# A change to a kernel

A Trainium2 kernel in Tile. Each change is traced through the code before it is run; then its result is given, and at the end why.

## The inputs

From the reference program:

~~~python
kernel_name = 'mk_adj_preln_d4_adj_64_105c52'
~~~

The reference program's inputs, by name, type and shape:

~~~text
x: float32 [3327, 64]
adj: float32 [3327, 3327]
L0_gnn_att_W: float32 [128, 1]
L0_gnn_att_b: float32 [1]
L1_gnn_weight: float32 [64, 64]
L1_gnn_bias: float32 [64]
L2_gnn_W_gat: float32 [64, 64]
L2_gnn_a_gat: float32 [128, 1]
L2_gnn_w_ih_e: float32 [192, 128]
L2_gnn_w_hh_e: float32 [192, 64]
L2_gnn_b_ih_e: float32 [192]
L2_gnn_b_hh_e: float32 [192]
L2_gnn_w_ih_n: float32 [192, 64]
L2_gnn_w_hh_n: float32 [192, 64]
L2_gnn_b_ih_n: float32 [192]
L2_gnn_b_hh_n: float32 [192]
L3_gnn_r: float32 [1]
L3_gnn_w_att: float32 [128, 1]
L3_gnn_b_att: float32 [1]
~~~

## The kernel

This version passes the check below. Parts that the changes do not touch are left out, as marked.

~~~python
import math
from contextlib import ExitStack
import concourse.bass as bass
import concourse.tile as tile
from concourse import mybir
from concourse.masks import make_identity
from concourse._compat import with_exitstack
F32 = mybir.dt.float32
BF = mybir.dt.bfloat16
F8 = mybir.dt.float8e4
AF = mybir.ActivationFunctionType
OP = mybir.AluOpType
AX = mybir.AxisListType
PSUM = bass.MemoryType.PSUM
N = 3327
P = 128
T = 26
NP = T * P
D = 64
BK = 416
LN2 = math.log(2.0)
MIN_NORM = 1e-15
CLIP = 1.0 - 1e-7
# ... lines 24 to 29 stand in the diff
    nc = tc.nc
    V, G, A, PE = nc.vector, nc.gpsimd, nc.scalar, nc.tensor
    const = ctx.enter_context(tc.tile_pool(name="const", bufs=1))
    ident = const.tile([P, P], F32, name="ident")
    make_identity(nc, ident)
    offdiag = const.tile([P, P], F32, name="offdiag")
    V.tensor_scalar(offdiag, ident, -1.0, 1.0, op0=OP.mult, op1=OP.add)
    ones_bf = const.tile([P, P], BF, name="ones_bf")
    V.memset(ones_bf, 1.0)
    def column(value, name):
        t = const.tile([P, 1], F32, name=name)
        V.memset(t, value)
        return t
    one_c = column(1.0, "one_c")
    tiny_c = column(1e-19, "tiny_c")
    nodes = const.tile([P, T], F32, name="nodes")
    V.memset(nodes, 1.0)
    G.affine_select(out=nodes, in_=nodes, pattern=[[-P, T]], compare_op=OP.is_gt, fill=0.0,
# ... lines 48 to 56 stand in the diff
    with nc.allow_non_contiguous_dma(reason="the diagonal"):
        nc.scalar.dma_start(dcol, bass.AP(tensor=adjT.tensor, offset=adjT.offset,
                                          ap=[[NP + 1, P], [P * (NP + 1), T], [1, 1]]))
    def wide(t, n=D):
        return t[:, :, None].to_broadcast([P, T, n])
    def bcast_rows(dram, n=1):
        return bass.AP(tensor=dram.tensor, offset=dram.offset, ap=[[0, P], [1, n]])
    def sqrt_(pool, src, name):
        s0 = pool.tile(list(src.shape), F32, name=name)
        rc = pool.tile(list(src.shape), F32, name=name + "_r")
        A.activation(s0, src, AF.Sqrt)
        V.reciprocal(rc, s0)
        V.tensor_mul(rc, rc, src)
        V.tensor_add(s0, s0, rc)
        V.tensor_scalar(s0, s0, 0.5, None, op0=OP.mult)
        return s0
    def norm_relu(pool, h, dst=None):
        s = pool.tile([P, T], F32, name="ln_s")
        V.reduce_sum(s, X, axis=AX.X)
        V.tensor_scalar(s, s, 1.0 / D, None, op0=OP.mult)
        V.tensor_sub(h, X, wide(s))
# ... lines 78 to 80 left out
        V.reduce_sum(v, sq, axis=AX.X)
        V.tensor_scalar(v, v, 1.0 / D, LN_EPS, op0=OP.mult, op1=OP.add)
        sd = sqrt_(pool, v, "ln_sd")
        V.reciprocal(sd, sd)
        V.tensor_mul(h, h, wide(sd))
        if dst is not None:
            h = h.rearrange("p (o k) d -> p o k d", o=2)
        V.tensor_scalar(h if dst is None else dst, h, 0.0, None, op0=OP.max)
    def to_columns(psum, dst, src, rows, post=None):
        for t0 in range(0, T, 4):
            n = min(4, T - t0)
            pt = psum.tile([P, 4 * P], F32, name="pt")
            for k in range(n):
                PE.transpose(pt[:rows, k * P:(k + 1) * P], src[:, t0 + k, :], ident)
            A.activation(dst[:, t0 * P:(t0 + n) * P], pt[:rows, :n * P], AF.Copy)
    def to_rows(psum, src, rows, use):
        per = 512 // rows
        for t0 in range(0, T, per):
            n = min(per, T - t0)
            pt = psum.tile([P, 512], F32, name="pt")
            for k in range(n):
                PE.transpose(pt[:, k * rows:(k + 1) * rows], src[:, (t0 + k) * P:(t0 + k + 1) * P],
                             ident[:rows, :rows])
            use(t0, n, pt[:, :n * rows].rearrange("p (t d) -> p t d", d=rows))
    def split3(pool, src, name):
# ... lines 106 to 108 left out
        for k in range(3):
# ... lines 110 to 113 left out
            parts.append(part)
        return parts
    def drop_diagonal(a, b, c0, w):
        lo, hi = max(b * P, c0), min((b + 1) * P, c0 + w)
        if lo < hi:
            s = a[:, lo - c0:hi - c0]
            G.tensor_tensor(s, s, offdiag[:, lo - b * P:hi - b * P], op=OP.mult,
                            **({"saturate": False} if a.dtype == F8 else {}))
    def move(tp, hs, x2, m, s, q, r, min_norm2, um, maxn2, isqc):
        def dot(a, b_, name):
            prod = tp.tile([P, T, D], F32, name="prod", bufs=2)
            V.tensor_mul(prod, a, b_)
            o = tp.tile([P, T], F32, name=name)
            V.reduce_sum(o, prod, axis=AX.X)
            return o
        def axpby(a, xx, b_, yy, name):
            o = tp.tile([P, T, D], F32, name=name)
            o2 = tp.tile([P, T, D], F32, name="prod", bufs=2)
            V.tensor_mul(o, xx, wide(a))
            V.tensor_mul(o2, yy, wide(b_))
            V.tensor_add(o, o, o2)
            return o
        ca = dot(hs, m, "ca")
        V.scalar_tensor_tensor(ca, ca, 2.0, s, op0=OP.mult, op1=OP.subtract)
        if q is not None:
            V.tensor_sub(ca, ca, q)
        bx = tp.tile([P, T], F32, name="bx")
        V.tensor_scalar(bx, x2, -1.0, 1.0, op0=OP.mult, op1=OP.add)
        vv = axpby(ca, hs, bx, m, "vv")
        f = tp.tile([P, T], F32, name="f")
        V.tensor_scalar(f, bx, MIN_NORM, None, op0=OP.max)
        th = tp.tile([P, T], F32, name="th")
        if r is None:
            V.tensor_mul(vv, vv, wide(f))
            p2 = dot(vv, vv, "p2")
            by = tp.tile([P, T], F32, name="by")
            V.tensor_scalar(by, p2, -1.0, 1.0, op0=OP.mult, op1=OP.add)
            g = tp.tile([P, T], F32, name="g")
            V.tensor_scalar(g, by, MIN_NORM, None, op0=OP.max)
            V.reciprocal(g, g)
            t = tp.tile([P, T], F32, name="t")
            V.tensor_scalar(t, x2, min_norm2, None, op0=OP.max)
            t = sqrt_(tp, t, "ts")
            V.tensor_mul(t, t, g)
            V.tensor_scalar(t, t, 1e-4, None, op0=OP.max)
            A.activation(th, t, AF.Tanh)
            V.reciprocal(t, t)
            V.tensor_mul(th, th, t)
            V.tensor_mul(th, th, g)
            second = tp.tile([P, T, D], F32, name="second")
            V.tensor_mul(second, hs, wide(th))
            point, p2, bp = vv, p2, by
        else:
            t = dot(vv, vv, "t")
            V.tensor_scalar(t, t, 1e-8, None, op0=OP.max)
            t = sqrt_(tp, t, "ts")
            V.reciprocal(f, f)
            V.scalar_tensor_tensor(t, f, um, t, op0=OP.mult, op1=OP.max)
            A.activation(th, t, AF.Tanh)
            V.reciprocal(t, t)
            V.tensor_mul(th, th, t)
            V.tensor_mul(vv, vv, wide(th))
            point, second, p2, bp = hs, vv, x2, bx
        y2 = dot(second, second, "y2")
        xy = dot(point, second, "xy")
        V.tensor_scalar(xy, xy, 2.0, 1.0, op0=OP.mult, op1=OP.add)
        a1 = tp.tile([P, T], F32, name="a1")
        V.tensor_add(a1, xy, y2)
        res = axpby(a1, point, bp, second, "res")
        V.tensor_mul(y2, y2, p2)
        V.tensor_add(y2, y2, xy)
        V.tensor_scalar(y2, y2, MIN_NORM, None, op0=OP.max)
        V.reciprocal(y2, y2)
        V.tensor_mul(res, res, wide(y2))
        n2 = dot(res, res, "n2")
        V.tensor_scalar(n2, n2, maxn2, None, op0=OP.max)
        n2 = sqrt_(tp, n2, "ns")
        V.reciprocal(n2, n2)
        V.tensor_scalar(n2, n2, 1.0 - 0.004, 1.0, op0=OP.mult, op1=OP.min)
        if isqc is not None:
            V.tensor_scalar(n2, n2, isqc, None, op0=OP.mult)
        V.tensor_mul(res, res, wide(n2))
        V.tensor_add(X, X, res)
    def hyperbolic_series(att, b_att, r, min_norm, min_norm2, ok, masks=None):
        W = 512
# ... lines 199 to 206 stand in the diff
            XT = pers.tile([P, NP], F32, name="XT")
            ET = pers.tile([D, NP], BF, name="ET")
            FT = pers.tile([D, NP], BF, name="FT")
# ... lines 210 to 218 stand in the diff
                bcol = tp.tile([P, 1], F32, name="bcol")
                nc.scalar.dma_start(bcol, bcast_rows(b_att))
                E = tp.tile([P, T, D], F32, name="E")
# ... lines 222 to 228 stand in the diff
                                base=-9, channel_multiplier=1)
                V.tensor_copy(pick, pick32)
                def both(t, k, n):
                    return t.rearrange("p t (g c) -> p t g c", g=2)[:, :, :, k:k + n]
                def twice(t):
                    return t[:, :, None, :].to_broadcast([P, T, 2, t.shape[-1]])
                def parts3(x_, name):
                    o = tp.tile([P, T, 3], F32, name=name)
                    lo = tp.tile([P, T], F32, name=name + "_r")
                    pb = tp.tile([P, T], BF, name=name + "_b")
                    for k in range(3):
                        V.tensor_copy(pb, x_ if k == 0 else lo)
                        V.tensor_copy(o[:, :, k], pb)
                        if k < 2:
                            V.tensor_sub(lo, x_ if k == 0 else lo, o[:, :, k])
                    return o
                H = tp.tile([P, T, D], F32, name="H")
                norm_relu(tp, H)
# ... lines 247 to 269 stand in the diff
                V.scalar_tensor_tensor(good, x2, X2_MIN, nodes, op0=OP.is_ge, op1=OP.mult)
                V.reduce_sum(ok, good, axis=AX.X)
                V.tensor_scalar(ia, x2, 1.0, None, op0=OP.subtract)
# ... lines 273 to 289 stand in the diff
                    V.tensor_copy(both(E, k, src.shape[-1]), twice(src))
                G.memset(both(E, 6, 3), 1.0)
                for k, src in ((0, p0), (3, hm0), (5, h0)):
# ... lines 293 to 315 stand in the diff
                    V.tensor_mul(sq, H, wlr[:, k, None, :].to_broadcast([P, T, D]))
                    V.reduce_sum(o, sq, axis=AX.X)
                    V.tensor_mul(o, o, z)
                V.tensor_scalar(right, right, bcol, None, op0=OP.add)
                pl = parts3(left, "pl")
                V.tensor_copy(F[:, :, 9:12], pl)
# ... lines 322 to 332 stand in the diff
                    V.tensor_copy(leftB[:, :n], Ll[:, 0, :n])
                    for b2 in range(T // 2):
                        if masks is None:
                            adj = wk.tile([P, 2, W], F32, name="adj", bufs=4)[:, :, :n]
                            nc.sync.dma_start(adj, adjT[2 * b2 * P:(2 * b2 + 2) * P, cs]
                                              .rearrange("(s p) i -> p s i", p=P))
                            for s in range(2):
                                drop_diagonal(adj[:, s, :], 2 * b2 + s, c0, n)
                        else:
                            adj = masks[b2][:, :, cs]
                        sig = wk.tile([P, 2, W], F32, name="sig")[:, :, :n]
                        for s in range(2):
                            A.activation(sig[:, s, :], leftB[:, :n], AF.Sigmoid,
# ... lines 346 to 359 stand in the diff
                        w = wk.tile([P, 2, W], F32, name="w")[:, :, :n]
# ... lines 361 to 393 stand in the diff
            pers = st.enter_context(tc.tile_pool(name="hy", bufs=1))
            rows = pers.tile([P, T, D + 2], F32, name="rows")
            LdT = pers.tile([D + 2, NP], F32, name="LdT")
            L2T = pers.tile([D + 2, NP], F32, name="L2T")
            RT = pers.tile([D + 2, NP], F32, name="RT")
            leftB = pers.tile([P, NP], F32, name="leftB")
            accT = pers.tile([D + 2, NP], F32, name="accT")
            right = pers.tile([P, T], F32, name="right")
            floor = pers.tile([P, 1], F32, name="floor")
            um = pers.tile([P, 1], F32, name="um")
            maxn2 = pers.tile([P, 1], F32, name="maxn2")
            lns = pers.tile([P, 1], F32, name="lns")
            lnb = pers.tile([P, 1], F32, name="lnb")
            isqc = None
            hs = rows[:, :, :D]
            x2 = rows[:, :, D]
            with tc.tile_pool(name="hyp", bufs=1) as tp, tc.tile_pool(name="hyps", bufs=2, space=PSUM) as ps:
                w_l = tp.tile([D, 1], F32, name="w_l")
                w_r = tp.tile([D, 1], F32, name="w_r")
# ... lines 413 to 418 left out
                H = tp.tile([P, T, D], F32, name="H")
                norm_relu(tp, H)
                sq = tp.tile([P, T, D], F32, name="sq")
                V.tensor_mul(sq, H, H)
                V.reduce_sum(x2, sq, axis=AX.X)
                V.memset(floor, 1e-7)
                V.memset(maxn2, min_norm2)
                if r is None:
                    V.memset(um, min_norm)
                    V.memset(lns, 1.0)
                    V.memset(lnb, 0.0)
                    V.tensor_copy(hs, H)
                else:
# ... lines 432 to 434 left out
                    V.reciprocal(cc, cc)
                    sqc = sqrt_(tp, cc, "sqc")
                    isqc = pers.tile([P, 1], F32, name="isqc")
                    V.reciprocal(isqc, sqc)
                    V.tensor_scalar(um, sqc, min_norm, None, op0=OP.mult)
                    V.tensor_mul(lns, cc, sqc)
                    V.tensor_scalar(lns, lns, 1.0, None, op0=OP.max)
                    V.reciprocal(lns, lns)
                    A.activation(lnb, lns, AF.Ln)
                    V.tensor_scalar(lnb, lnb, 0.5, None, op0=OP.mult)
                    V.tensor_scalar(maxn2, cc, min_norm2, None, op0=OP.mult)
                    V.tensor_max(floor, floor, maxn2)
                    V.tensor_scalar(hs, H, sqc, None, op0=OP.mult)
                    V.tensor_scalar(x2, x2, cc, None, op0=OP.mult)
                V.memset(rows[:, :, D + 1:], 1.0)
                rows2 = tp.tile([P, T, D + 2], F32, name="rows2")
                V.tensor_copy(rows2[:, :, :D], hs)
                V.memset(rows2[:, :, D:D + 1], 1.0)
                V.tensor_copy(rows2[:, :, D + 1], x2)
                z = tp.tile([P, T], F32, name="z")
                V.tensor_scalar(z, x2, floor, None, op0=OP.max)
                z = sqrt_(tp, z, "zs")
                zc = tp.tile([P, T], F32, name="zc")
                v = tp.tile([P, T], F32, name="zv")
                lu = tp.tile([P, T], F32, name="zlu")
                lv = tp.tile([P, T], F32, name="zlv")
                V.tensor_scalar(zc, z, CLIP, None, op0=OP.min)
                V.tensor_scalar(v, zc, -1.0, 1.0, op0=OP.mult, op1=OP.add)
                A.activation(lu, zc, AF.Ln, bias=one_c)
                A.activation(lv, v, AF.Ln)
                V.scalar_tensor_tensor(v, zc, 1.0, v, op0=OP.add, op1=OP.subtract)
                V.scalar_tensor_tensor(v, zc, 2.0, v, op0=OP.mult, op1=OP.subtract)
                V.tensor_sub(lu, lu, lv)
                V.tensor_add(lu, lu, v)
                V.reciprocal(z, z)
                V.scalar_tensor_tensor(z, lu, 0.5, z, op0=OP.mult, op1=OP.mult)
                xt = tp.tile([P, T, D], F32, name="xt")
                V.tensor_mul(xt, H, wide(z))
                to_columns(ps, LdT, rows, D + 2)
# ... lines 474 to 487 left out
                V.tensor_scalar(right, pr, bcol, None, op0=OP.add)
            with tc.tile_pool(name="hyadj", bufs=3) as ap, tc.tile_pool(name="hyw", bufs=2) as wk, \
                    tc.tile_pool(name="hyps", bufs=3, space=PSUM) as ps, \
                    tc.tile_pool(name="hyacc", bufs=1, space=PSUM) as pa, \
                    tc.manual_schedule(engines={mybir.EngineType.Activation}):
                for c in range(NP // W):
                    c0 = c * W
                    acc = [pa.tile([D + 2, BK], F32, name=f"acc{h}") for h in range(2)]
                    for b2 in range(T // 2):
                        adj = ap.tile([P, 2, W], F32, name="adj")
                        nc.sync.dma_start(adj, adjT[2 * b2 * P:(2 * b2 + 2) * P, c0:c0 + W]
                                          .rearrange("(s p) i -> p s i", p=P))
                        sig = wk.tile([P, 2, W], F32, name="sig")
                        for s in range(2):
                            b = 2 * b2 + s
                            drop_diagonal(adj[:, s, :], b, c0, W)
                            A.activation(sig[:, s, :], leftB[:, c0:c0 + W], AF.Sigmoid,
                                         bias=right[:, b:b + 1])
                        A.preload_act_table_set("natural_log_exp_and_others")
                        G.tensor_tensor(adj, adj, sig, op=OP.mult)
                        pair = []
                        for s in range(2):
                            b = 2 * b2 + s
                            dm = wk.tile([P, W], F32, name="dm")
                            df = wk.tile([P, W], F32, name="df")
                            for h in range(2):
                                cs = slice(c0 + h * BK, c0 + (h + 1) * BK)
                                hc = slice(h * BK, (h + 1) * BK)
# ... lines 516 to 519 left out
                                V.tensor_scalar(dm[:, hc], den, MIN_NORM, None, op0=OP.max)
                                V.scalar_tensor_tensor(df[:, hc], dm[:, hc], floor, dd,
                                                       op0=OP.mult, op1=OP.max)
                            p = wk.tile([P, W], F32, name="p")
                            G.tensor_tensor(p, dm, df, op=OP.mult)
                            y = wk.tile([P, W], F32, name="y")
                            A.activation(y, p, AF.Ln, bias=tiny_c, scale=lns)
                            A.activation(y, y, AF.Exp, bias=lnb, scale=-0.5)
                            q = wk.tile([P, W], F32, name="q")
                            A.activation(q, y, AF.Square)
                            G.tensor_tensor(q, q, p, op=OP.mult)
                            V.scalar_tensor_tensor(y, q, 3.0, y, op0=OP.subtract, op1=OP.mult)
                            z = wk.tile([P, W], F32, name="z")
                            V.tensor_mul(z, df, y)
                            V.tensor_scalar(z, z, -0.5, CLIP, op0=OP.mult, op1=OP.min)
                            v = wk.tile([P, W], F32, name="v")
                            V.tensor_scalar(v, z, -1.0, 1.0, op0=OP.mult, op1=OP.add)
                            pair.append((y, z, v))
                        A.preload_act_table_set("natural_log")
                        for s, (y, z, v) in enumerate(pair):
                            b = 2 * b2 + s
                            lu = wk.tile([P, W], F32, name="lu")
                            lv = wk.tile([P, W], F32, name="lv")
                            A.activation(lu, z, AF.Ln, bias=one_c)
                            A.activation(lv, v, AF.Ln)
                            V.scalar_tensor_tensor(v, z, 1.0, v, op0=OP.add, op1=OP.subtract)
                            V.scalar_tensor_tensor(v, z, 2.0, v, op0=OP.mult, op1=OP.subtract)
                            G.tensor_tensor(lu, lu, lv, op=OP.subtract)
                            G.tensor_tensor(lu, lu, v, op=OP.add)
                            V.tensor_mul(lu, lu, y)
                            w = wk.tile([P, W], F32, name="w")
                            V.scalar_tensor_tensor(w, lu, -0.25, adj[:, s, :], op0=OP.mult, op1=OP.mult)
                            for h in range(2):
                                PE.matmul(acc[h], rows[:, b, :], w[:, h * BK:(h + 1) * BK],
                                          start=(b == 0), stop=(b == T - 1))
                    for h in range(2):
                        A.activation(accT[:, c0 + h * BK:c0 + (h + 1) * BK], acc[h], AF.Copy)
            with tc.tile_pool(name="hye", bufs=1) as tp, tc.tile_pool(name="hyps", bufs=2, space=PSUM) as ps:
                M = tp.tile([P, T, D + 2], F32, name="M")
                to_rows(ps, accT, D + 2,
                        lambda t0, n, src: V.tensor_copy(M[:, t0:t0 + n, :], src))
                move(tp, hs, x2, M[:, :, :D], M[:, :, D + 1], M[:, :, D], r, min_norm2, um, maxn2, isqc)
    def decay_sum():
        W = 4 * BK
        K = 128.0
        with ExitStack() as st:
            pers = st.enter_context(tc.tile_pool(name="dc", bufs=1))
            outT = pers.tile([D, NP], F32, name="outT")
            after = pers.tile([P, P], BF, name="after")
            ebias = pers.tile([P, 1], F32, name="ebias")
            V.memset(ebias, -K * LN2)
            bias = pers.tile([D, 1], F32, name="bias")
            nc.scalar.dma_start(bias, bias1)
            with tc.tile_pool(name="dcp", bufs=1) as tp, tc.tile_pool(name="dcps", bufs=2, space=PSUM) as ps:
                tri = tp.tile([P, P], F32, name="tri")
                V.memset(tri, 1.0)
                G.affine_select(out=tri, in_=tri, pattern=[[-1, P]], compare_op=OP.is_gt, fill=0.0,
                                base=0, channel_multiplier=1)
                V.scalar_tensor_tensor(after, ident, -K, tri, op0=OP.mult, op1=OP.add)
                wt = tp.tile([D, D], F32, name="wt")
                nc.sync.dma_start(wt, w1)
                H = tp.tile([P, T, D], F32, name="H")
                norm_relu(tp, H)
                hT = tp.tile([D, NP], F32, name="hT")
                to_columns(ps, hT, H, D)
# ... lines 585 to 593 left out
            with tc.tile_pool(name="dcadj", bufs=4) as ap, tc.tile_pool(name="dcw", bufs=3) as wk, \
                    tc.tile_pool(name="dcps", bufs=2, space=PSUM) as ps, \
                    tc.tile_pool(name="dcacc", bufs=1, space=PSUM) as pa:
                for c in range(NP // W):
                    c0 = c * W
                    acc = [pa.tile([D, BK], F32, name=f"acc{h}") for h in range(4)]
                    S = None
                    for b in range(T - 1, -1, -1):
                        adj = ap.tile([P, W], F32, name="adj")
                        nc.sync.dma_start(adj, adjT[b * P:(b + 1) * P, c0:c0 + W])
                        mask = wk.tile([P, W], BF, name="mask")
                        V.tensor_scalar(mask, adj, 0.0, None, op0=OP.not_equal)
                        for g in range(2):
                            rk = ps.tile([P, 2, 512], F32, name="rk")
                            for h in range(2):
                                cs = slice((2 * g + h) * BK, (2 * g + h + 1) * BK)
                                PE.matmul(rk[:, h, :BK], after, mask[:, cs], start=True, stop=(S is None))
                                if S is not None:
                                    PE.matmul(rk[:, h, :BK], ones_bf, S[:, cs], start=False, stop=True)
                            e = wk.tile([P, 2, BK], F32, name="e")
                            A.activation(e, rk[:, :, :BK], AF.Exp, scale=-LN2, bias=ebias)
                            w = wk.tile([P, 2, BK], BF, name="w")
                            V.scalar_tensor_tensor(w, rk[:, :, :BK], 100.0 - K, e, op0=OP.is_lt, op1=OP.mult)
                            for h in range(2):
                                for k in range(3):
                                    PE.matmul(acc[2 * g + h], parts[k][:, b, :], w[:, h, :],
                                              start=(b == T - 1 and k == 0), stop=(b == 0 and k == 2))
                        if b:
                            S2 = wk.tile([P, W], BF, name="S")
                            if S is None:
                                G.tensor_copy(S2, mask)
                            else:
                                G.tensor_tensor(S2, S, mask, op=OP.add)
                            S = S2
                    for h in range(4):
                        A.activation(outT[:, c0 + h * BK:c0 + (h + 1) * BK], acc[h], AF.Identity, bias=bias)
            with tc.tile_pool(name="dcps", bufs=2, space=PSUM) as ps:
                to_rows(ps, outT, D, lambda t0, n, src: V.tensor_add(
                    X[:, t0:t0 + n, :], X[:, t0:t0 + n, :], src))
    def signed_gat():
        W = 2 * BK
        with ExitStack() as st:
            pers = st.enter_context(tc.tile_pool(name="gt", bufs=1))
            H = pers.tile([P, T, D], F32, name="H")
            hT = pers.tile([D, NP], F32, name="hT")
            ns = pers.tile([P, NP], F32, name="ns")
# ... lines 640 to 657 left out
            V.tensor_copy(swap[:, :D], ident[:, D:])
            V.tensor_copy(swap[:, D:], ident[:, :D])
            gru = {}
            for k, wi, wh, bi, bh, rows_ in (("e", wih_e, whh_e, bih_e, bhh_e, 2 * D),
# ... lines 662 to 665 left out
                bht = pers.tile([D, 3], F32, name="bh" + k)
# ... lines 667 to 670 left out
                nc.scalar.dma_start(bht, bh)
                V.tensor_add(brz, bit, bht)
                gru[k] = wit, wht, bit, bht, brz
            with tc.tile_pool(name="gtp", bufs=1) as tp, tc.tile_pool(name="gtps", bufs=2, space=PSUM) as ps:
                norm_relu(tp, H)
                to_columns(ps, hT, H, D)
                parts = split3(pers, H, "h3")
            with tc.tile_pool(name="gtadj", bufs=3) as ap, tc.tile_pool(name="gtw", bufs=3) as wk, \
                    tc.tile_pool(name="gtacc", bufs=1, space=PSUM) as pa:
                for c in range(NP // W):
                    c0 = c * W
                    pn, pc, pv = ([pa.tile([P, BK], F32, name=f"{n}{h}") for h in range(2)]
                                  for n in ("pn", "pc", "pv"))
                    for b in range(T):
# ... lines 685 to 688 left out
                        for k, (op, sign) in enumerate(((OP.is_gt, 1.0), (OP.is_lt, -1.0))):
                            mk = wk.tile([P, W], BF, name=f"mask{k}")
                            V.tensor_scalar(mk, adj, 0.0, None, op0=op)
                            masks.append(mk)
                            vl = wk.tile([P, W], F32, name=f"value{k}")
                            A.activation(vl, adj, AF.Relu, scale=sign)
                            values.append(vl)
                        for h in range(2):
                            cs = slice(h * BK, (h + 1) * BK)
                            first, last = b == 0, b == T - 1
                            for k in range(2):
                                o = slice(k * D, (k + 1) * D)
# ... lines 701 to 704 left out
                                PE.matmul(pv[h][o, :], H[:, b, :], values[k][:, cs], start=first, stop=last)
                    for h in range(2):
                        cs = slice(c0 + h * BK, c0 + (h + 1) * BK)
                        A.activation(ns[:, cs], pn[h], AF.Copy)
                        V.tensor_copy(cnt[:, cs], pc[h])
                        A.activation(val[:, cs], pv[h], AF.Copy)
            esT = pers.tile([D, NP], F32, name="esT")
            oT = pers.tile([D, NP], F32, name="oT")
            with tc.tile_pool(name="gte", bufs=2) as tp, tc.tile_pool(name="gtps", bufs=1, space=PSUM) as ps:
                for k in range(NP // BK):
                    cs = slice(k * BK, (k + 1) * BK)
                    def mm(lhsT, rhs, name, rows_=P):
# ... lines 717 to 719 left out
                        A.activation(t, o, AF.Copy)
                        return t
                    hp = mm(bd, ns[:, cs], "hp")
                    e1 = mm(a12, hp, "e1")
                    e2 = mm(swap, e1, "e2")
                    c1 = cnt[:, cs]
                    c2 = mm(swap, c1, "c2")
# ... lines 727 to 733 left out
                    for e in (e1, e2):
                        V.tensor_sub(e, e, mx)
                        A.activation(e, e, AF.Exp)
# ... lines 737 to 740 left out
                    V.reciprocal(mx, mx)
# ... lines 742 to 745 left out
                    A.activation(esT[:, cs], po, AF.Copy)
            with tc.tile_pool(name="gte", bufs=2) as tp, tc.tile_pool(name="gtps", bufs=2, space=PSUM) as ps:
                for k in range(NP // BK):
                    cs = slice(k * BK, (k + 1) * BK)
                    outs = []
                    for g, xin in (("e", ns[:, cs]), ("n", esT[:, cs])):
# ... lines 752 to 754 left out
                        for i, nm in enumerate(("pr", "pz")):
# ... lines 756 to 759 left out
                            A.activation(sg, pg, AF.Sigmoid, bias=brz[:, i:i + 1])
                            gate.append(sg)
# ... lines 762 to 766 left out
                        V.scalar_tensor_tensor(nn, ph, bht[:, 2:3], gate[0], op0=OP.add, op1=OP.mult)
                        V.tensor_add(nn, nn, pi)
                        A.activation(nn, nn, AF.Tanh, bias=bit[:, 2:3])
# ... lines 770 to 773 left out
                        outs.append(o)
                    V.tensor_add(oT[:, cs], outs[0], outs[1])
            with tc.tile_pool(name="gte", bufs=2) as tp, tc.tile_pool(name="gtps", bufs=2, space=PSUM) as ps:
                def use(t0, n, src):
                    o = tp.tile([P, 8, D], F32, name="o")
                    V.tensor_mul(o[:, :n, :], src, dcol[:, t0:t0 + n, None].to_broadcast([P, n, D]))
                    V.tensor_add(X[:, t0:t0 + n, :], X[:, t0:t0 + n, :], o[:, :n, :])
                to_rows(ps, oT, D, use)
    def to_pairs(psum, dst, src):
        for t0 in range(0, T // 2, 4):
            n = min(4, T // 2 - t0)
            pt = psum.tile([P, 4 * P], F32, name="pt")
            for k in range(n):
                t = t0 + k
                PE.transpose(pt[:, k * P:(k + 1) * P], src[:, t, :, :].rearrange("p o d -> p (o d)"), ident)
            A.activation(dst[:, t0 * P:(t0 + n) * P], pt[:, :n * P], AF.Copy)
    def from_pairs(psum, src, use):
        for t0 in range(0, T // 2, 4):
            n = min(4, T // 2 - t0)
            pt = psum.tile([P, 4, 2, D], F32, name="pt")
            for k in range(n):
                PE.transpose(pt[:, k, :, :], src[:, (t0 + k) * P:(t0 + k + 1) * P], ident)
            use(t0, n, pt[:, :n, :, :].rearrange("p t h d -> p h t d"))
    def plain_decay(masks, ok):
        W = NP // 4
        K = 200.0
        with ExitStack() as st:
            pers = st.enter_context(tc.tile_pool(name="pd", bufs=1))
            outP = pers.tile([P, 2 * W], F32, name="outP")
            after = pers.tile([P, P], BF, name="after")
# ... lines 804 to 807 left out
            bias = pers.tile([P, 1], F32, name="bias")
            nc.scalar.dma_start(bias[:D], bias1)
            nc.scalar.dma_start(bias[D:], bias1)
            with tc.tile_pool(name="pdp", bufs=1) as tp, tc.tile_pool(name="pdps", bufs=2, space=PSUM) as ps:
                tri = tp.tile([P, P], F32, name="tri")
                V.memset(tri, 1.0)
                G.affine_select(out=tri, in_=tri, pattern=[[-1, P]], compare_op=OP.is_gt, fill=0.0,
                                base=0, channel_multiplier=1)
                V.scalar_tensor_tensor(after, ident, -K, tri, op0=OP.mult, op1=OP.add)
# ... lines 817 to 819 left out
                H = tp.tile([P, T, D], F32, name="H")
# ... lines 821 to 832 left out
            with tc.tile_pool(name="pdw", bufs=3) as wk, tc.tile_pool(name="pdacc", bufs=1, space=PSUM) as pa:
                for c in range(2):
                    acc = [pa.tile([P, BK], F32, name=f"acc{h}") for h in range(2)]
# ... lines 836 to 870 left out
            with tc.tile_pool(name="pdps", bufs=2, space=PSUM) as ps:
                from_pairs(ps, outP, lambda t0, n, src: V.tensor_add(
                    X2[:, :, t0:t0 + n, :], X2[:, :, t0:t0 + n, :], src))
    def plain_gat(masks):
        HP = NP // 2
        C = HP // BK
        C2 = T // 2
        with ExitStack() as st:
            pers = st.enter_context(tc.tile_pool(name="pg", bufs=1))
            H = pers.tile([P, T // 2, 2, D], F32, name="H")
# ... lines 881 to 903 left out
            with tc.tile_pool(name="pgp", bufs=1) as tp, tc.tile_pool(name="pgps", bufs=2, space=PSUM) as ps:
# ... lines 905 to 907 left out
            with tc.tile_pool(name="pgacc", bufs=1, space=PSUM) as pa:
                acc = [pa.tile([P, BK], F32, name=f"acc{k}") for k in range(C)]
# ... lines 910 to 922 left out
            with tc.tile_pool(name="pge", bufs=2) as tp, tc.tile_pool(name="pgps", bufs=2, space=PSUM) as ps:
# ... lines 924 to 959 left out
            with tc.tile_pool(name="pge", bufs=2) as tp, tc.tile_pool(name="pgps", bufs=2, space=PSUM) as ps:
# ... lines 961 to 973 left out
    with tc.tile_pool(name="masks", bufs=1) as mp:
# ... lines 975 to 981 left out
    with tc.tile_pool(name="okps", bufs=1, space=PSUM) as ps:
        po = ps.tile([1, 3], F32, name="po")
        PE.matmul(po, one_c, ok, start=True, stop=True)
        V.reduce_sum(bad, po, axis=AX.X)
# ... lines 986 to 995 left out
def kernel(x, adj, L0_gnn_att_W, L0_gnn_att_b, L1_gnn_weight, L1_gnn_bias, L2_gnn_W_gat, L2_gnn_a_gat,
# ... lines 997 to 1017 left out
    for i, a in enumerate(given):
        a = np.ascontiguousarray(a)
        arrays[f"in_{i}"] = a
        args.append(nc.dram_tensor(f"in_{i}", a.shape, mybir.dt.from_np(a.dtype), kind="ExternalInput").ap())
    args.append(nc.dram_tensor("out_0", (NP, D), F32, kind="ExternalOutput").ap())
# ... lines 1023 to 1026 left out
~~~

## The check

Each version is built for the chip and then run in the instruction-level simulator with its race detector on. The run must end, and the outputs must be finite and agree with the reference within bounds. A version can fail by a data race, a semaphore race, a deadlock, NaN or inf, wrong values, a read of memory that it has not written, or a refusal by the build. The simulator fills memory that was never written with NaN and refuses most reads of bytes that still belong to an earlier tile. Tile gives a tile its slot at its first write; tiles of one tag take their slots in the order in which the code first writes them, while other ready work may be reordered; a deadlock over slots is found when the kernel is built.

## Change 1, to the kernel above

~~~diff
--- before.py
+++ after.py
@@ -24,6 +24,7 @@
 LN_EPS = 1e-5
 G0, G1, G2, G3 = -0.3851200397, -1.4315723663, 0.0289761757, 1.8129648238
 X2_MIN = 22.0
+ARTANH_CLIP = 0.5 * math.log((2.0 - 2.0 ** -23) * 2.0 ** 23)
 @with_exitstack
 def tile_gnn4(ctx: ExitStack, tc: tile.TileContext, x, adjT, att0, b0, w1, bias1, w_gat, a_gat,
               wih_e, whh_e, bih_e, bhh_e, wih_n, whh_n, bih_n, bhh_n, r3, att3, b3, out):
@@ -48,9 +49,6 @@
                     base=N, channel_multiplier=-1)
     k_c = column(1.0 - 2.0 * G1, "k_c")
     shift_c = column(G2 - G1, "shift_c")
-    halves = const.tile([P, D], F32, name="halves")
-    V.tensor_copy(halves[:D], ident[:D, :D])
-    V.tensor_copy(halves[D:], ident[D:, D:])
     X = const.tile([P, T, D], F32, name="X")
     X2 = X.rearrange("p (h t) d -> p h t d", h=2)
     dcol = const.tile([P, T], F32, name="dcol")
@@ -199,8 +197,7 @@
         NF = 12
         with ExitStack() as st:
             pers = st.enter_context(tc.tile_pool(name="hs", bufs=1))
-            rows = pers.tile([P, T, D], F32, name="rows")
-            rows0 = pers.tile([P, T, 32], F32, name="rows0")
+            rows = pers.tile([P, T, D + 1], F32, name="rows")
             hs = pers.tile([P, T, D], F32, name="hs")
             x2 = pers.tile([P, T], F32, name="x2")
             ia = pers.tile([P, T], F32, name="ia")
@@ -210,9 +207,10 @@
             pick = pers.tile([NF, P], BF, name="pick")
             right = pers.tile([P, T], F32, name="right")
             M = pers.tile([P, T, D + 1], F32, name="M")
+            root = pers.tile([P, T], F32, name="root")
             maxn2 = pers.tile([P, 1], F32, name="maxn2")
             um = pers.tile([P, 1], F32, name="um")
-            isqc = None
+            isqc = pers.tile([P, 1], F32, name="isqc")
             with tc.tile_pool(name="hsp", bufs=1) as tp, tc.tile_pool(name="hsps", bufs=2, space=PSUM) as ps:
                 wlr = tp.tile([P, 2, D], F32, name="wlr")
                 nc.sync.dma_start(wlr, bcast_rows(att, 2 * D).rearrange("p (k d) -> p k d", k=2))
@@ -222,7 +220,6 @@
                 F = tp.tile([P, T, D], F32, name="F")
                 G.memset(E, 0.0)
                 G.memset(F, 0.0)
-                G.memset(rows0, 0.0)
                 pick32 = tp.tile([NF, P], F32, name="pick32")
                 G.memset(pick32, 1.0)
                 G.affine_select(out=pick32, in_=pick32, pattern=[[0, P]], compare_op=OP.is_ge, fill=0.0,
@@ -247,23 +244,19 @@
                 sq = tp.tile([P, T, D], F32, name="ln_sq")
                 V.tensor_mul(sq, H, H)
                 V.reduce_sum(x2, sq, axis=AX.X)
-                floor = tp.tile([P, 1], F32, name="floor")
-                V.memset(floor, 1e-7)
                 V.memset(maxn2, min_norm2)
                 if r is None:
-                    V.memset(um, min_norm)
-                    V.tensor_copy(hs, H)
+                    V.memset(isqc, 1.0)
+                    A.activation(hs, H, AF.Copy)
                 else:
                     cc = tp.tile([P, 1], F32, name="cc")
                     nc.scalar.dma_start(cc, bcast_rows(r))
                     V.tensor_mul(cc, cc, cc)
                     V.reciprocal(cc, cc)
                     sqc = sqrt_(tp, cc, "sqc")
-                    isqc = pers.tile([P, 1], F32, name="isqc")
                     V.reciprocal(isqc, sqc)
-                    V.tensor_scalar(um, sqc, min_norm, None, op0=OP.mult)
+                    V.tensor_scalar(um, sqc, min_norm / MIN_NORM, None, op0=OP.mult)
                     V.tensor_scalar(maxn2, cc, min_norm2, None, op0=OP.mult)
-                    V.tensor_max(floor, floor, maxn2)
                     V.tensor_scalar(hs, H, sqc, None, op0=OP.mult)
                     V.tensor_scalar(x2, x2, cc, None, op0=OP.mult)
                 good = tp.tile([P, T], F32, name="good")
@@ -273,17 +266,16 @@
                 V.reciprocal(ia, ia)
                 ia2 = tp.tile([P, T], F32, name="ia2")
                 V.tensor_scalar(ia2, ia, 2.0, None, op0=OP.mult)
-                V.tensor_mul(rows, hs, wide(ia2))
-                x0 = tp.tile([P, T], F32, name="x0")
+                V.tensor_mul(rows[:, :, :D], hs, wide(ia2))
+                x0 = rows[:, :, D]
                 V.scalar_tensor_tensor(x0, x2, 1.0, ia, op0=OP.add, op1=OP.mult)
                 for t0 in range(0, T, 4):
                     n = min(4, T - t0)
                     pt = ps.tile([P, 4 * P], F32, name="pt")
                     for k in range(n):
-                        PE.transpose(pt[:D, k * P:(k + 1) * P], rows[:, t0 + k, :], ident)
-                        PE.matmul(pt[D:, k * P:(k + 1) * P], rows[:, t0 + k, :], ident, start=True, stop=True)
+                        PE.transpose(pt[:D, k * P:(k + 1) * P], rows[:, t0 + k, :D], ident)
+                        PE.matmul(pt[D:, k * P:(k + 1) * P], rows[:, t0 + k, :D], ident, start=True, stop=True)
                     A.activation(XT[:, t0 * P:(t0 + n) * P], pt[:, :n * P], AF.Copy)
-                V.tensor_copy(rows0[:, :, 0], x0)
                 p0 = parts3(x0, "p0")
                 h0, hm0, m0, l0 = p0[:, :, 0:1], p0[:, :, 0:2], p0[:, :, 1:2], p0[:, :, 2:3]
                 for k, src in ((0, h0.to_broadcast([P, T, 3])), (3, m0.to_broadcast([P, T, 2])), (5, l0)):
@@ -293,23 +285,11 @@
                     V.tensor_scalar(both(F, k, src.shape[-1]), twice(src), -1.0, None, op0=OP.mult)
                 k0 = parts3(k_c.to_broadcast([P, T]), "k0")
                 V.tensor_copy(both(F, 6, 3), twice(k0))
+                root_ = sqrt_(tp, x2, "zs")
+                V.tensor_copy(root, root_)
                 z = tp.tile([P, T], F32, name="z")
-                V.tensor_scalar(z, x2, floor, None, op0=OP.max)
-                z = sqrt_(tp, z, "zs")
-                zc = tp.tile([P, T], F32, name="zc")
-                v = tp.tile([P, T], F32, name="zv")
-                lu = tp.tile([P, T], F32, name="zlu")
-                lv = tp.tile([P, T], F32, name="zlv")
-                V.tensor_scalar(zc, z, CLIP, None, op0=OP.min)
-                V.tensor_scalar(v, zc, -1.0, 1.0, op0=OP.mult, op1=OP.add)
-                A.activation(lu, zc, AF.Ln, bias=one_c)
-                A.activation(lv, v, AF.Ln)
-                V.scalar_tensor_tensor(v, zc, 1.0, v, op0=OP.add, op1=OP.subtract)
-                V.scalar_tensor_tensor(v, zc, 2.0, v, op0=OP.mult, op1=OP.subtract)
-                V.tensor_sub(lu, lu, lv)
-                V.tensor_add(lu, lu, v)
-                V.reciprocal(z, z)
-                V.scalar_tensor_tensor(z, lu, 0.5, z, op0=OP.mult, op1=OP.mult)
+                V.reciprocal(z, root)
+                V.tensor_scalar(z, z, ARTANH_CLIP, None, op0=OP.mult)
                 left = tp.tile([P, T], F32, name="left")
                 for k, o in ((0, left), (1, right)):
                     sq = tp.tile([P, T, D], F32, name="ln_sq")
@@ -322,11 +302,11 @@
                 for dst, src in ((ET, E), (FT, F)):
                     to_columns(ps, dst, src, D)
             with tc.tile_pool(name="hsw", bufs=3) as wk, tc.tile_pool(name="hsps", bufs=3, space=PSUM) as ps, \
-                    tc.tile_pool(name="hsacc", bufs=1, space=PSUM) as pa:
+                    tc.tile_pool(name="hsacc", bufs=2, space=PSUM) as pa:
                 for c0 in range(0, NP, W):
                     n = min(W, NP - c0)
                     cs = slice(c0, c0 + n)
-                    accs = [pa.tile([P, W], F32, name=f"acc{k}") for k in range(2)]
+                    acc = pa.tile([D + 1, W], F32, name="acc")
                     Ll = ps.tile([P, 2, W], F32, name="L")
                     PE.matmul(Ll[:, 0, :n], pick, FT[:NF, cs], start=True, stop=True)
                     leftB = wk.tile([P, W], F32, name="leftB", bufs=2)
@@ -346,14 +326,13 @@
                                          bias=right[:, 2 * b2 + s:2 * b2 + s + 1])
                         G.tensor_tensor(sig, adj, sig, op=OP.mult)
                         L = ps.tile([P, 2, W], F32, name="L")[:, :, :n]
+                        blocks = [slice((2 * b2 + s) * P, (2 * b2 + s + 1) * P) for s in range(2)]
                         for s in range(2):
-                            q, e = slice(s * D, (s + 1) * D), slice(s * 32, s * 32 + 9)
-                            b = slice((2 * b2 + s) * P, (2 * b2 + s + 1) * P)
-                            PE.matmul(L[:, s, :], XT[q, b], XT[q, cs], start=True, stop=False)
+                            q = slice(s * D, (s + 1) * D)
+                            PE.matmul(L[:, s, :], XT[q, blocks[s]], XT[q, cs], start=True, stop=False)
                         for s in range(2):
-                            q, e = slice(s * D, (s + 1) * D), slice(s * 32, s * 32 + 9)
-                            b = slice((2 * b2 + s) * P, (2 * b2 + s + 1) * P)
-                            PE.matmul(L[:, s, :], ET[e, b], FT[e, cs], start=False, stop=True)
+                            e = slice(s * 32, s * 32 + 9)
+                            PE.matmul(L[:, s, :], ET[e, blocks[s]], FT[e, cs], start=False, stop=True)
                         y = wk.tile([P, 2, W], F32, name="y", bufs=2)[:, :, :n]
                         A.activation(y, L, AF.Square, scale=-0.5, bias=shift_c)
                         V.scalar_tensor_tensor(L, y, G3, L, op0=OP.add, op1=OP.mult)
@@ -361,33 +340,119 @@
                         V.tensor_mul(w, L, sig)
                         for s in range(2):
                             b = 2 * b2 + s
-                            PE.matmul(accs[0][s * D:(s + 1) * D, :n], rows[:, b, :], w[:, s, :],
-                                      start=b2 == 0, stop=b2 == T // 2 - 1)
-                        for s in range(2):
-                            b = 2 * b2 + s
-                            g = b % 4 * 32
-                            PE.matmul(accs[1][g:g + 32, :n], rows0[:, b, :], w[:, s, :],
-                                      start=b < 4, stop=b >= T - 4)
-                    sums = []
-                    for k in range(2):
-                        a = wk.tile([P, W], F32, name=f"sum{k}", bufs=1)
-                        A.activation(a[:, :n], accs[k][:, :n], AF.Copy)
-                        sums.append(a)
+                            PE.matmul(acc[:, :n], rows[:, b, :], w[:, s, :], start=b == 0, stop=b == T - 1)
+                    a = wk.tile([D + 1, W], F32, name="sum", bufs=2)
+                    A.activation(a[:, :n], acc[:, :n], AF.Copy)
                     t0, nt = c0 // P, n // P
                     Lm = ps.tile([P, 2, W], F32, name="L")[:, 0, :nt * (D + 1)].rearrange(
                         "p (t d) -> p t d", d=D + 1)
                     for k in range(nt):
-                        PE.matmul(Lm[:, k, :D], sums[0][:, k * P:(k + 1) * P], halves, start=True, stop=True)
-                        PE.matmul(Lm[:, k, D:], sums[1][:, k * P:(k + 1) * P], one_c, start=True, stop=True)
-                    V.tensor_copy(M[:, t0:t0 + nt, :], Lm)
+                        PE.transpose(Lm[:, k, :], a[:, k * P:(k + 1) * P], ident[:D + 1, :D + 1])
+                    A.activation(M[:, t0:t0 + nt, :], Lm, AF.Copy)
             with tc.tile_pool(name="hse", bufs=1) as tp:
-                V.tensor_scalar(ia, ia, -0.5 * G0, None, op0=OP.mult)
-                sq0 = tp.tile([P, T], F32, name="sq0")
-                V.tensor_mul(sq0, M[:, :, D], ia)
-                V.tensor_scalar(ia, ia, 0.5, None, op0=OP.mult)
-                m = tp.tile([P, T, D], F32, name="m")
-                V.tensor_mul(m, M[:, :, :D], wide(ia))
-                move(tp, hs, x2, m, sq0, None, r, min_norm2, um, maxn2, isqc)
+                def new(name):
+                    return tp.tile([P, T], F32, name=name)
+                def mul(name, a, b):
+                    o = new(name)
+                    V.tensor_mul(o, a, b)
+                    return o
+                def dot(a, b, name):
+                    prod = tp.tile([P, T, D], F32, name="prod", bufs=2)
+                    V.tensor_mul(prod, a, b)
+                    o = new(name)
+                    V.reduce_sum(o, prod, axis=AX.X)
+                    return o
+                k1 = new("k1")
+                V.tensor_scalar(k1, ia, -0.25 * G0, None, op0=OP.mult)
+                Mx = M[:, :, :D]
+                hm = dot(hs, Mx, "hm")
+                mm = dot(Mx, Mx, "mm")
+                V.tensor_mul(hm, hm, k1)
+                V.tensor_mul(mm, mm, k1)
+                V.tensor_mul(mm, mm, k1)
+                ca = mul("ca", M[:, :, D], k1)
+                V.tensor_sub(ca, hm, ca)
+                V.tensor_scalar(ca, ca, 2.0, None, op0=OP.mult)
+                bx = new("bx")
+                V.tensor_scalar(bx, x2, -1.0, 1.0, op0=OP.mult, op1=OP.add)
+                cx, bh = mul("cx", ca, x2), mul("bh", bx, hm)
+                vh = new("vh")
+                V.tensor_add(vh, cx, bh)
+                v2 = mul("v2", ca, cx)
+                V.scalar_tensor_tensor(bh, ca, 2.0, bh, op0=OP.mult, op1=OP.mult)
+                V.tensor_add(v2, v2, bh)
+                bb = mul("bb", bx, bx)
+                V.tensor_mul(bb, bb, mm)
+                V.tensor_add(v2, v2, bb)
+                th = new("th")
+                t = new("t")
+                if r is None:
+                    f = MIN_NORM
+                    p2 = new("p2")
+                    V.tensor_scalar(p2, v2, f * f, None, op0=OP.mult)
+                    by, g = new("by"), new("g")
+                    V.tensor_scalar(by, p2, -1.0, 1.0, op0=OP.mult, op1=OP.add)
+                    V.tensor_scalar(g, by, MIN_NORM, None, op0=OP.max)
+                    V.reciprocal(g, g)
+                    V.tensor_mul(t, root, g)
+                    A.activation(th, t, AF.Tanh)
+                    V.reciprocal(t, t)
+                    V.tensor_mul(th, th, t)
+                    V.tensor_mul(th, th, g)
+                    y2 = mul("y2", th, th)
+                    V.tensor_mul(y2, y2, x2)
+                    V.scalar_tensor_tensor(vh, vh, f, th, op0=OP.mult, op1=OP.mult)
+                else:
+                    V.tensor_scalar(t, v2, 1e-8, None, op0=OP.max)
+                    t = sqrt_(tp, t, "ts")
+                    V.tensor_scalar(t, t, um, None, op0=OP.max)
+                    A.activation(th, t, AF.Tanh)
+                    V.reciprocal(t, t)
+                    V.tensor_mul(th, th, t)
+                    y2 = mul("y2", th, th)
+                    V.tensor_mul(y2, y2, v2)
+                    V.tensor_mul(vh, vh, th)
+                    p2 = x2
+                V.tensor_scalar(vh, vh, 2.0, 1.0, op0=OP.mult, op1=OP.add)
+                a1 = new("a1")
+                V.tensor_add(a1, vh, y2)
+                V.tensor_mul(y2, y2, p2)
+                V.tensor_add(y2, y2, vh)
+                V.tensor_scalar(y2, y2, MIN_NORM, None, op0=OP.max)
+                V.reciprocal(y2, y2)
+                ah, am = new("ah"), new("am")
+                if r is None:
+                    V.tensor_scalar(a1, a1, f, None, op0=OP.mult)
+                    V.tensor_mul(ah, a1, ca)
+                    V.tensor_mul(am, a1, bx)
+                    V.tensor_mul(by, by, th)
+                    V.tensor_add(ah, ah, by)
+                else:
+                    V.tensor_mul(th, th, bx)
+                    V.tensor_mul(ah, th, ca)
+                    V.tensor_mul(am, th, bx)
+                    V.tensor_add(ah, ah, a1)
+                V.tensor_mul(ah, ah, y2)
+                V.tensor_mul(am, am, y2)
+                n2 = mul("n2", ah, x2)
+                V.scalar_tensor_tensor(hm, hm, 2.0, am, op0=OP.mult, op1=OP.mult)
+                V.tensor_add(n2, n2, hm)
+                V.tensor_mul(n2, n2, ah)
+                V.tensor_mul(mm, mm, am)
+                V.tensor_mul(mm, mm, am)
+                V.tensor_add(n2, n2, mm)
+                V.tensor_scalar(n2, n2, maxn2, None, op0=OP.max)
+                n2 = sqrt_(tp, n2, "ns")
+                V.reciprocal(n2, n2)
+                V.tensor_scalar(n2, n2, 1.0 - 0.004, 1.0, op0=OP.mult, op1=OP.min)
+                V.tensor_scalar(n2, n2, isqc, None, op0=OP.mult)
+                V.tensor_mul(ah, ah, n2)
+                V.tensor_mul(am, am, n2)
+                V.tensor_mul(am, am, k1)
+                for a, b in ((hs, ah), (Mx, am)):
+                    prod = tp.tile([P, T, D], F32, name="prod", bufs=2)
+                    V.tensor_mul(prod, a, wide(b))
+                    V.tensor_add(X, X, prod)
     def hyperbolic(att, b_att, r, min_norm, min_norm2):
         W = 2 * BK
         with ExitStack() as st:
~~~

### Trace

1. The hunks in order.
 - Constants: `ARTANH_CLIP` is added.
 - `halves` leaves the const pool.
 - Pool `hs`: `rows` becomes [P,26,65], `rows0` goes, `root` is added, and `isqc` is always allocated.
 - Preparation: `floor` goes, `hs` is copied on ScalarE when `r is None`, and `um` is scaled by `min_norm / MIN_NORM` and written only with `r`.
 - `x0` becomes a view of `rows[:, :, D]`; the transposes read `:D`.
 - Scale `z`: the clamped log chain becomes `sqrt_(tp, x2, "zs")`, a reciprocal and a constant.
 - Main loop: one `acc` [65,512] in `hsacc` with bufs=2 replaces two tags; `sum` is [65,512] with bufs=2; two fold matmuls become one transpose into tag `L`.
 - `hse`: `move` is replaced by scalar algebra on [P,T] tiles.

2. `ARTANH_CLIP` is 0.5·(ln(2−2^-23)+23·ln 2) = 0.5·(0.693+15.942) = 8.318. In fp32 `CLIP` = 1−1e-7 rounds to 1−2^-23, whose artanh is 0.5·ln((2−2^-23)/2^-23), the same number. The old z was artanh(min(root, CLIP))/root. A real node that passes `X2_MIN` has root ≥ 4.69, so the clip always applied. The constant is right for those nodes.

3. PSUM in the main loop. `L` is [P,2,512] fp32, 2 banks, bufs=3, so 6 banks. `acc` is one bank with bufs=2, so 2 banks. The total is 8 of the 8 banks in the Trainium skill's PSUM page. Per column chunk, tag `L` is taken by `Ll`, 13 `L` tiles and `Lm`, each with readers that finish independently of the next tile. No slot cycle appears.

4. Accumulation in `acc`. With b = 2·b2+s, `start=b == 0` holds only for b2=0, s=0, and `stop` at b=25. All 26 matmuls write the same 65 partitions and n columns, so one start clears the bits and 25 additions follow. The last chunk has n = 3328−6·512 = 256. This closes correctly.

5. Fold. `a[:, k*P:(k+1)*P]` is [65,128], `ident[:D + 1, :D + 1]` is [65,65], and the output is [128,65] fp32. For nt=4 the bank holds 260 of 512 words. The transposes add nothing to each other, so clearing bits does no harm. ScalarE may read PSUM and write `M`; 512 columns give 4 tiles and 256 give 2, which cover all 26. Every column of `a` that is read was written.

6. Is `x0` written before its readers? `V.scalar_tensor_tensor(x0, x2, 1.0, ia, ...)` writes column 64, and `V.tensor_mul(rows[:, :, :D], hs, wide(ia2))` the others. The matmuls with `rows[:, b, :]` come later in code order, and Tile tracks the dependency. Closed.

7. `um` has no writer when `r is None`, but its only reader is `V.tensor_scalar(t, t, um, ...)` in the other branch. `isqc` is written in both branches. Printed lines show no use of `halves` after its removal; lines left out could contain one and do not decide here.

8. The algebra in `hse`. Old m = M·ia·(−0.25·G0) and sq0 = M0·ia·(−0.5·G0), so k1 gives m and 2·k1 gives sq0; `ca` = 2(hm − k1·M0) matches. `v2` = ca²·x2 + 2·ca·bx·hm + bx²·mm matches |ca·hs + bx·m|². For `r is None`, f = MIN_NORM because bx = 1−x2 is negative on real nodes. `ah` = a1·f·ca + by·th and `am` = a1·f·bx match. With `r`, `ah` = a1 + bx·th·ca and `am` = bx·th·bx match. `n2` is ah²·x2 + 2·ah·am·hm + am²·mm. The final factor k1 on `am` restores m from `Mx`. Real nodes get correct formulas.

9. Memory and operands. `rows0` frees 3328 bytes per partition and `rows` grows by 104, so space shrinks in `hs`. `hse` has two `prod` buffers in place of the several [P,T,D] tiles of `move`. The [P,1] scalars are fp32. Nothing new is illegal.

10. The removed clamps. Old: `V.tensor_scalar(z, x2, floor, None, op0=OP.max)` before the root. New: `root_ = sqrt_(tp, x2, "zs")` on raw x2. Inside, `A.activation(s0, src, AF.Sqrt)`, `V.reciprocal(rc, s0)` and `V.tensor_mul(rc, rc, src)` run. For x2 = 0 this is s0 = 0, rc = 1/0 = inf, then inf·0 = NaN. Can x2 be 0?

11. T·P = 3328 and N = 3327, so one row pads the grid: p=127, t=25. `nodes` is N − p − 128·t > 0, which is 3327−127−3200 = 0 there, so that row is masked. The mask acts only on `good`, not on the data for z. `norm_relu` subtracts the row mean and multiplies by 1/sqrt(var+1e-5). A constant row, zeros included, gives h = 0 exactly, hence x2 = 0 exactly.

12. How the padding row is filled stands in lines left out (997 to 1017, and the load of `X`). Zeros would be the ordinary filling, but no printed line proves it. The old floor covered exactly this row; `X2_MIN` cannot, since it only counts good nodes and selects nothing per row.

13. Consequence if the row is zero. `root`[127,25] is NaN, so z and `right`[127,25] are NaN. For b2=12, s=1 the Sigmoid uses `bias=right[:, 25:26]`, so row 127 of `sig` is NaN for every column. `G.tensor_tensor(sig, adj, sig, op=OP.mult)` gives 0·NaN = NaN, so a zero adjacency row does not mask it. `V.tensor_mul(w, L, sig)` keeps it, and the b=25 matmul contracts over the partition, which spreads NaN to all of `acc`, `M` and `X`.

14. A second exposure on that row: `V.tensor_mul(t, root, g)` followed by `V.reciprocal(t, t)` has lost both the `min_norm2` and the `1e-4` clamp. Even a clean zero root would give inf times tanh(0) = NaN. Layer 3 also takes the raw root; a padding row holding only a bias could be nonzero there, but layer 0 is met first.

15. Weighing. Synchronisation, PSUM, shapes and the real-node algebra hold. The one serious place is the unclamped root on the padding row: a constant row turns it into NaN in layer 0 on every schedule. It passes only if the unseen host code fills row 3327 with a row that varies. The forecast is NaN, with that uncertainty kept.

Verdict before the run: it produces NaN or inf (chance of passing: 36 in 100).

### Result

The version produced NaN or inf.

~~~text
NonfiniteError: zs_r_250 has 1 nonfinite elements, 0.030048076923076924%
~~~

## Trying a fix

Steps 10 to 13 found this fault: `zs_r_250` is the `zs_r` tile of `sqrt_(tp, x2, "zs")`, and 1 nonfinite element of P·T = 3328 is 0.03005 percent, most likely the padding row. The root needs its floor back; step 14's reciprocal reads that same root.

~~~diff
--- before.py
+++ after.py
@@ -286,7 +286,8 @@
                 k0 = parts3(k_c.to_broadcast([P, T]), "k0")
                 V.tensor_copy(both(F, 6, 3), twice(k0))
-                root_ = sqrt_(tp, x2, "zs")
+                z = tp.tile([P, T], F32, name="z")
+                V.tensor_scalar(z, x2, 1e-7, None, op0=OP.max)
+                root_ = sqrt_(tp, z, "zs")
                 V.tensor_copy(root, root_)
-                z = tp.tile([P, T], F32, name="z")
                 V.reciprocal(z, root)
                 V.tensor_scalar(z, z, ARTANH_CLIP, None, op0=OP.mult)
~~~

A zero `x2` now gives a root near 3.16e-4, so the reciprocal inside `sqrt_`, that for `z` and the later one of `t` are finite. Real nodes above `X2_MIN` keep their values, and no tile is added. What remains is what the early stop hid: rounding in the expanded `v2` and `n2`, and the main loop, which takes all 8 PSUM banks but was already accepted by the build. That risk is modest. Chance of passing: 85 in 100.

The patched version passed the check.

The run confirms that flooring `x2` before the root removes the nonfinite element, and that the clamp lost in front of `t` needs no patch of its own; the patched version was not run on a chip. The patch cures the fault. It gives up only the removal of that floor, as one more VectorE instruction on [128, 26]. That the element is the padding row rests on left-out lines, as the cause's "most likely" allows.

## Why change 1 failed

The deciding rule is fp32 arithmetic in the code: `sqrt_` multiplies the reciprocal of the root by its input, so it needs an input above zero. In the earlier passing kernel `floor`, at least 1e-7, kept it there. The message does not say at which instruction the check fired.

On a chip (not run) the NaN would likely also reach `right`, `sig` and, through the b = 25 matmul, all of `acc`.

The trace in hindsight. The forecast was right, by the real cause. Step 11 overstates "A constant row, zeros included, gives h = 0 exactly": zeros do, but the fp32 sum of 64 equal nonzero values can round, so the mean need not equal them. Step 15 repeats this when it says that a constant row gives NaN and that only a row that varies passes. Step 12 rested on left-out lines for the filling; the single nonfinite element supports a zero result on one row. Step 7's doubt about `halves` is gone, since the patched version passed. The second exposure, step 14's unclamped `t`, is closed in the patched version by the same floor: for a zero `x2`, `root` is about 3.16e-4 and `g` is 1 in layer 0, so `t` is positive. The spread in step 13 was not observed, since the check stopped at `zs_r`.

To carry over. When a change drops a floor in front of a square root and reciprocal because real rows make it inactive, evaluate the padding rows too: a mask that only feeds a validity flag does not keep their NaN out of a matmul.
